# A change to a kernel

A Trainium2 kernel in raw Bass. Each change is traced through the code before it is run; then its result is given, and at the end why.

## The inputs

The reference program's inputs, by name, type and shape:

~~~text
dense_ctx: float32 [2048, 16]
ids: int32 [2048, 39]
tbl_0: float32 [12500, 16]
tbl_1: float32 [12500, 16]
tbl_2: float32 [12500, 16]
tbl_3: float32 [1250, 16]
tbl_4: float32 [1000, 16]
tbl_5: float32 [1000, 16]
tbl_6: float32 [125000, 16]
tbl_7: float32 [1000, 16]
tbl_8: float32 [125000, 16]
tbl_9: float32 [125000, 16]
tbl_10: float32 [125000, 16]
tbl_11: float32 [12500, 16]
tbl_12: float32 [1250, 16]
tbl_13: float32 [12500, 16]
tbl_14: float32 [1000, 16]
tbl_15: float32 [1250, 16]
tbl_16: float32 [1250, 16]
tbl_17: float32 [1250, 16]
tbl_18: float32 [125000, 16]
tbl_19: float32 [12500, 16]
tbl_20: float32 [1000, 16]
tbl_21: float32 [125000, 16]
tbl_22: float32 [125000, 16]
tbl_23: float32 [1250, 16]
tbl_24: float32 [125000, 16]
tbl_25: float32 [1000, 16]
tbl_26: float32 [1000, 16]
tbl_27: float32 [12500, 16]
tbl_28: float32 [1000, 16]
tbl_29: float32 [1000, 16]
tbl_30: float32 [12500, 16]
tbl_31: float32 [125000, 16]
tbl_32: float32 [1000, 16]
tbl_33: float32 [1250, 16]
tbl_34: float32 [1000, 16]
tbl_35: float32 [1000, 16]
tbl_36: float32 [1000, 16]
tbl_37: float32 [125000, 16]
tbl_38: float32 [1000, 16]
W_top1: float32 [272, 512]
b_top1: float32 [512]
W_top2: float32 [512, 256]
b_top2: float32 [256]
W_top3: float32 [256, 1]
L0_rec_W0: float32 [1521, 128]
L0_rec_W1: float32 [2496, 128]
L0_rec_W2: float32 [2496, 128]
L0_rec_b0: float32 [128]
L0_rec_b1: float32 [128]
L0_rec_b2: float32 [128]
~~~

## The kernel

This version passes the check below. Lines that stand in the diff are not repeated here, as marked.

~~~python
from contextlib import ExitStack
# ... lines 2 to 7 stand in the diff
AX = mybir.AxisListType
FIELDS, DIM, BATCH = 39, 16, 2048
P = 128
HALF = 64
TILE = 512
BLOCKS = BATCH // P
D_PER_TILE = TILE // P
TILES = DIM // D_PER_TILE
COLS = BATCH * DIM
SHIFTS = FIELDS // 2 + 1
PAIR_CHUNKS = 7
# ... lines 19 to 31 stand in the diff
            return ctx.enter_context(nc.sbuf_tensor(name, shape, dt))
        def sem(name):
            return ctx.enter_context(nc.semaphore(name))
        ident = sb("ident", [P, P])
        ids = sb("ids_block", [P, FIELDS], U32)
        rows = sb("embedding_rows", [P, FIELDS * DIM])
        x_out = sb("x_out", [FIELDS, 2, TILE])
# ... lines 39 to 71 stand in the diff
        top1_bank = bank[3:7]
        top2_bank = bank[0:2]
        y_bank = bank[7]
        x_rows = nc.dram_tensor("x_rows", [X_ROWS, COLS], F32, kind="Internal").ap()
        ident_zero = sem("ident_zero")
# ... lines 77 to 85 stand in the diff
        gathered = sem("rows_gathered")
        transposed = sem("x_transposed")
        x_copied = sem("x_copied")
# ... lines 89 to 104 stand in the diff
        top2_out = sem("top2_out")
        y_made = sem("y_made")
        y_copied = sem("y_copied")
        y_stored = sem("y_stored")
        block = ctx.enter_context(nc.Block())
        def over_blocks(eng, body):
            body(0)
            with eng.Fori(1, LAST) as b:
                body(b)
            body(LAST)
        def last(b):
            return isinstance(b, int) and b == LAST
        def first(b):
            return isinstance(b, int) and b == 0
# ... lines 119 to 124 stand in the diff
            pool.wait_ge(ident_zero, 1)
            pool.affine_select(out=ident[:, :], in_=ident[:, :], compare_op=ALU.not_equal, fill=1.0,
                               base=0, pattern=[[-1, P]], channel_multiplier=1).then_inc(ident_ready, 1)
            def gather(b):
                if not first(b):
                    pool.wait_ge(gathered, b * (FIELDS * 16))
                pool.dma_start(ids[:, :], t["ids"][bass.ds(b * P, P), :]).then_inc(ids_loaded, 16)
                pool.wait_ge(ids_loaded, b * 16 + 16)
                if not first(b):
                    pool.wait_ge(transposed, b * TILES)
                pool.sem_inc(ids_in_place, 1)
                for f in range(FIELDS):
                    pool.indirect_dma_start(
                        out=rows[:, f * DIM:(f + 1) * DIM], out_offset=None, in_=t["tbl"][f],
                        in_offset=bass.IndirectOffsetOnAxis(ap=ids[:, f:f + 1], axis=0),
                    ).then_inc(gathered, 16)
# ... lines 141 to 163 stand in the diff
                for odd in range(2):
                    sp.dma_start(x_wide[odd * HALF:(odd + 1) * HALF, j % 2, :, :],
                                 x_window(odd, 2, WIDE_CHUNKS, 0, col, lead=HALF)
# ... lines 167 to 253 stand in the diff
        def _(pe):
            def transposes(b, j):
                n = b * TILES + j
                if not (first(b) and j < 2):
                    pe.wait_ge(x_copied, n - 1)
                    pe.sem_inc(x_bank_free, 1)
                bank_ = x_bank[j % 2]
                by_d = rows[:, :].rearrange("p (f d) -> p d f", d=DIM)
                for k in range(D_PER_TILE):
# ... lines 263 to 290 stand in the diff
                        pe.wait_ge(gathered, b * (FIELDS * 16) + 2 * FIELDS * 16)
                    if j >= TILES // 2 and not last(b):
                        transposes(b + 1, 2 * j - TILES)
# ... lines 294 to 312 stand in the diff
            def top_layers23(q):
                pe.wait_ge(top1_out, 4 * q + 4)
                if q:
                    pe.wait_ge(top2_out, 2 * q)
                for m in range(TOP2 // P):
                    for k in range(TOP1 // P):
                        ins = nc.tensor.matmul(top2_bank[m][:, :], wt2[:, k, m * P:(m + 1) * P],
                                               act1[:, q % 2, k, :], start=(k == 0), stop=(k == TOP1 // P - 1))
                    ins.then_inc(top2_made, 1)
                pe.wait_ge(top2_out, 2 * q + 2)
                if q:
                    pe.wait_ge(y_copied, q)
                for k in range(TOP2 // P):
# ... lines 326 to 334 stand in the diff
            for q in range(groups):
                if q + 1 < groups:
                    top_layer1(q + 1)
# ... lines 338 to 344 stand in the diff
                if j >= 2:
                    act.wait_ge(x_stored[j - 2], b * 32 + 32)
                elif not first(b):
                    act.wait_ge(x_stored[j + 2], b * 32)
                nc.scalar.activation(x_out[:, j % 2, :], x_bank[j % 2][0:FIELDS, :], ACT.Copy).then_inc(x_copied, 1)
                act.wait_ge(x_copied, n + 1)
                col = b * (P * DIM) + j * TILE
# ... lines 352 to 385 stand in the diff
                    if q >= 2 and m == 0:
                        act.wait_ge(top2_made, 2 * (q - 1))
# ... lines 388 to 394 stand in the diff
                    finish_top1(q + 1)
                for m in range(TOP2 // P):
                    act.wait_ge(top2_made, 2 * q + m + 1)
                    if q and m == 0:
                        act.wait_ge(y_made, q)
                    nc.scalar.activation(act2[:, m, :], top2_bank[m][:, :], ACT.Relu,
                                         bias=bt2[:, m:m + 1]).then_inc(top2_out, 1)
                act.wait_ge(y_made, q + 1)
                nc.scalar.activation(y_row[:, q * TILE:(q + 1) * TILE], y_bank[0:1, :], ACT.Copy).then_inc(y_copied, 1)
def kernel(**inputs):
    import numpy as np
    import concourse.bacc as bacc
# ... lines 407 to 413 stand in the diff
        "ids": given["ids"],
        "dense": np.ascontiguousarray(given["dense_ctx"].T),
        "W0": W0[(f * FIELDS + partner).ravel()].reshape(shape),
        "W0_mirror": W0[(partner * FIELDS + f).ravel()].reshape(shape),
        "W1": given["L0_rec_W1"], "W2": given["L0_rec_W2"],
        "b0": given["L0_rec_b0"], "b1": given["L0_rec_b1"], "b2": given["L0_rec_b2"],
        "Wt1": given["W_top1"], "bt1": given["b_top1"], "Wt2": given["W_top2"], "bt2": given["b_top2"],
        "Wt3": given["W_top3"],
    }
    for i in range(FIELDS):
        arrays[f"tbl_{i}"] = given[f"tbl_{i}"]
    nc = bacc.Bacc("TRN2", target_bir_lowering=False, num_devices=1)
    t = {n: nc.dram_tensor(f"in_{n}", a.shape, mybir.dt.from_np(a.dtype), kind="ExternalInput").ap()
         for n, a in arrays.items()}
    t["ids"] = t["ids"].bitcast(U32)
    t["tbl"] = [t[f"tbl_{i}"] for i in range(FIELDS)]
    t["out"] = nc.dram_tensor("out_y", (BATCH, 1), F32, kind="ExternalOutput").ap()
    build(nc, t)
    r = run_bass_kernel_spmd(nc, [{f"in_{n}": a for n, a in arrays.items()}], core_ids=[0])
    return r.results[0]["out_y"]
~~~

## The check

Each version is built for the chip and then run in the instruction-level simulator with its race detector on. The run must end, and the outputs must be finite and agree with the reference within bounds. A version can fail by a data race, a semaphore race, a deadlock, NaN or inf, wrong values, a read of memory that it has not written, or a refusal by the build. The simulator fills memory that was never written with NaN and refuses most reads of bytes that still belong to an earlier tile.

## Change 1, to the kernel above

~~~diff
--- before.py
+++ after.py
@@ -2,6 +2,7 @@
 import concourse.bass as bass
 from concourse import mybir
 F32 = mybir.dt.float32
+F32R = mybir.dt.float32r
 U32 = mybir.dt.uint32
 ALU = mybir.AluOpType
 ACT = mybir.ActivationFunctionType
@@ -19,13 +20,34 @@
 PAIR_GROUPS = 3
 PAIR_ROWS = PAIR_GROUPS * FIELDS
 WIDE_CHUNKS = (FIELDS + 1) // 2
-X_ROWS = FIELDS + SHIFTS - 1
-WIDE_RING = 8
-PAIR_RING = 4
+X_ROWS = FIELDS + PAIR_GROUPS * PAIR_CHUNKS - 1
+UNIT = 2
+CHUNKS = (PAIR_CHUNKS, WIDE_CHUNKS, WIDE_CHUNKS)
+SPLIT = ((1,), (1, 4, 7), (1, 3, 5, 7))
+FULL_RING = 4
+SPLIT_RING = 2
 TOP1, TOP2, DENSE = 512, 256, 16
 LAST = BLOCKS - 1
 def pair_rows(c):
-    return PAIR_ROWS if c else 2 * FIELDS
+    return PAIR_ROWS if c < PAIR_CHUNKS - 1 else 2 * FIELDS
+def shift(c, g):
+    return 3 * c + (1, 0, 2)[g]
+def units(layer):
+    return [(u, u * UNIT, min(u * UNIT + UNIT, CHUNKS[layer])) for u in range(-(-CHUNKS[layer] // UNIT))]
+def is_split(layer, u):
+    return u in SPLIT[layer]
+def units_before(layer, u, split):
+    order = [(l, v) for l in (1, 0, 2) for v, _, _ in units(l)]
+    return sum(is_split(*x) == split for x in order[:order.index((layer, u))])
+def weight_slot(layer, c):
+    kind = is_split(layer, c // UNIT)
+    return sum(is_split(layer, k // UNIT) == kind for k in range(c))
+PER_TILE = {k: sum(is_split(l, u) == k for l in range(3) for u, _, _ in units(l)) for k in (False, True)}
+AHEAD = {k: sum(is_split(0, u) == k for u, _, _ in units(0)) for k in (False, True)}
+SPLIT_CHUNKS = [sum(is_split(l, c // UNIT) for c in range(CHUNKS[l])) for l in range(3)]
+FINISH2_AT, FINISH0_AT = 1, 1
+assert len(SPLIT[1]) > FINISH2_AT and len(SPLIT[2]) > FINISH0_AT
+assert TILES * PER_TILE[False] % FULL_RING == 0 and TILES * PER_TILE[True] % SPLIT_RING == 0
 def build(nc, t):
     with ExitStack() as ctx:
         def sb(name, shape, dt=F32):
@@ -39,33 +61,43 @@
         x_base = sb("x_base", [PAIR_ROWS, TILE])
         x_pairs = sb("x_pairs", [PAIR_ROWS, PAIR_CHUNKS, TILE])
         x_wide = sb("x_wide", [P, 2, WIDE_CHUNKS, TILE])
-        pair_z = sb("pair_products", [PAIR_ROWS, PAIR_RING, TILE])
-        wide_z = sb("wide_products", [P, WIDE_RING, TILE])
+        z_full = sb("z_full", [P, FULL_RING, UNIT, TILE])
+        z_split = sb("z_split", [P, SPLIT_RING, UNIT, TILE])
+        z_hi = sb("z_hi", [P, SPLIT_RING, UNIT, TILE], F32R)
+        z_lo = sb("z_lo", [P, SPLIT_RING, UNIT, TILE], F32R)
         h1 = sb("h1_twice", [P, TILE])
         h2 = sb("h2_twice", [P, TILE])
-        w0 = sb("w0", [PAIR_ROWS, PAIR_CHUNKS, P])
-        w0_mirror = sb("w0_mirror", [PAIR_ROWS, PAIR_CHUNKS, P])
-        w1 = sb("w1", [P, WIDE_CHUNKS, P])
-        w2 = sb("w2", [P, WIDE_CHUNKS, P])
+        w_full = [sb(f"w{l}_full", [P, CHUNKS[l] - SPLIT_CHUNKS[l], P]) for l in range(3)]
+        w_hi = [sb(f"w{l}_hi", [P, SPLIT_CHUNKS[l], P], F32R) for l in range(3)]
+        w_lo = [sb(f"w{l}_lo", [P, SPLIT_CHUNKS[l], P], F32R) for l in range(3)]
         b0 = sb("b0", [P, 1])
         b1 = sb("b1", [P, 1])
         b2 = sb("b2", [P, 1])
-        wt1 = sb("wt1", [P, 2, TOP1])
-        wt1_dense = sb("wt1_dense", [DENSE, TOP1])
-        wt2 = sb("wt2", [P, TOP1 // P, TOP2])
-        wt3 = sb("wt3", [P, TOP2 // P])
         bt1 = sb("bt1", [P, TOP1 // P])
         bt2 = sb("bt2", [P, TOP2 // P])
+        wt3 = sb("wt3", [P, TOP2 // P])
         direct01 = sb("direct01", [P, 2, TILE])
         direct2 = sb("direct2", [P, TILE])
-        part01 = sb("part01", [P, TILES, P])
-        part2 = sb("part2", [P, TILES, P])
+        part01 = sb("part01", [P, P])
+        part2 = sb("part2", [P, P])
         tower01 = sb("tower01", [P, BATCH])
         tower2 = sb("tower2", [P, BATCH])
-        dense = x_pairs[0:DENSE, 0:BATCH // TILE, :].rearrange("p a n -> p (a n)")
-        act1 = x_wide[:, 0, 0:2 * TOP1 // P, :].rearrange("p (s m) n -> p s m n", s=2)
-        act2 = x_wide[:, 0, 8:8 + TOP2 // P, :]
-        y_row = x_wide[0:1, 0, 12:16, :].rearrange("p a n -> p (a n)")
+        stage = x_wide[:, 1, :, :].rearrange("p c n -> p (c n)")
+        at = 0
+        w_raw = []
+        for l in range(3):
+            w_raw.append(stage[:, at:at + CHUNKS[l] * P].rearrange("p (c s) -> p c s", s=P))
+            at += CHUNKS[l] * P
+        w0_mirror = stage[:, at:at + PAIR_CHUNKS * P].rearrange("p (c s) -> p c s", s=P)
+        late = x_pairs[:, :, :].rearrange("p c n -> p (c n)")
+        wt1_dense = late[0:DENSE, 0:TOP1]
+        free = x_wide[:, 0, :, :].rearrange("p c n -> p (c n)")
+        wt1 = free[:, 0:2 * TOP1].rearrange("p (k s) -> p k s", k=2)
+        wt2 = free[:, 2 * TOP1:4 * TOP1].rearrange("p (k s) -> p k s", k=TOP1 // P)
+        dense = late[0:DENSE, TOP1:TOP1 + BATCH]
+        act1 = x_wide[:, 0, 4:12, :].rearrange("p (s m) n -> p s m n", s=2)
+        act2 = x_wide[:, 0, 12:12 + TOP2 // P, :]
+        y_row = x_wide[0:1, 0, 14:18, :].rearrange("p a n -> p (a n)")
         bank = [ctx.enter_context(nc.psum_tensor(f"bank{i}", [P, TILE], F32)) for i in range(8)]
         acc0, acc1, acc2 = bank[0:3]
         x_bank = bank[3:5]
@@ -77,9 +109,11 @@
         ident_ready = sem("ident_ready")
         cin_weights = sem("cin_weights_loaded")
         top_weights = sem("top_weights_loaded")
-        dense_loaded = sem("dense_loaded")
-        w0_ready = sem("w0_ready")
-        pad_ready = sem("pad_ready")
+        biases_loaded = sem("biases_loaded")
+        pad_zero = sem("pad_zero")
+        w0_added = sem("w0_added")
+        w_hi_made = sem("w_hi_made")
+        weights_ready = sem("weights_ready")
         ids_loaded = sem("ids_loaded")
         ids_in_place = sem("ids_in_place")
         x_bank_free = sem("x_bank_free")
@@ -89,16 +123,17 @@
         x_stored = [sem(f"x_stored{i}") for i in range(TILES)]
         pairs_loaded = sem("x_pairs_loaded")
         wide_loaded = [sem(f"x_wide_loaded{i}") for i in range(2)]
-        pair_made = sem("pair_products_made")
-        pair_used = sem("pair_products_used")
-        wide_made = sem("wide_products_made")
-        wide_used = sem("wide_products_used")
+        full_made = sem("full_units_made")
+        full_used = sem("full_units_used")
+        z_made = sem("split_z_made")
+        hi_made = sem("split_hi_made")
+        lo_made = sem("split_lo_made")
+        split_used = sem("split_units_used")
         out0 = sem("layer0_out")
         out1 = sem("layer1_out")
         out2 = sem("layer2_out")
-        part01_made = sem("part01_made")
-        part2_made = sem("part2_made")
-        tower_made = sem("tower_made")
+        sums01 = sem("tower01_sums")
+        sums2 = sem("tower2_sums")
         top1_made = sem("top1_made")
         top1_out = sem("top1_out")
         top2_made = sem("top2_made")
@@ -119,6 +154,22 @@
         def x_window(row, row_step, count, rows_in, col, lead=None):
             outer = [COLS, rows_in] if lead is None else [0, lead]
             return bass.AP(x_rows.tensor, row * COLS + col, [outer, [row_step * COLS, count], [1, TILE]])
+        def unit_no(b, j, layer, u):
+            kind = is_split(layer, u)
+            if layer == 0:
+                if first(b) and j == 0:
+                    return sum(is_split(0, v) == kind for v in range(u))
+                j = j - 1
+            n = AHEAD[kind] + j * PER_TILE[kind] + units_before(layer, u, kind)
+            return n if first(b) else b * (TILES * PER_TILE[kind]) + n
+        def slot(layer, j, u):
+            return unit_no(0, j, layer, u) % (SPLIT_RING if is_split(layer, u) else FULL_RING)
+        def wait_z_made(eng, b, j, layer):
+            u = units(layer)[-1][0]
+            eng.wait_ge(z_made if is_split(layer, u) else full_made, unit_no(b, j, layer, u) + 1)
+        def wait_accumulated(eng, b, j, layer):
+            u = units(layer)[-1][0]
+            eng.wait_ge(split_used if is_split(layer, u) else full_used, unit_no(b, j, layer, u) + 1)
         @block.gpsimd
         def _(pool):
             pool.memset(ident[:, :], 0.0).then_inc(ident_zero, 1)
@@ -141,23 +192,32 @@
             over_blocks(pool, gather)
         @block.sync
         def _(sp):
-            sp.dma_start(w0[:, :, :], t["W0"].rearrange("c r s -> r c s")).then_inc(cin_weights, 16)
-            sp.dma_start(w0_mirror[:, :, :], t["W0_mirror"].rearrange("c r s -> r c s")).then_inc(cin_weights, 16)
+            sp.wait_ge(pad_zero, 1)
+            sp.dma_start(w_raw[0][0:PAIR_ROWS, :, :], t["W0"].rearrange("c r s -> r c s")).then_inc(cin_weights, 16)
+            mirror = t["W0_mirror"].rearrange("c r s -> r c s")
+            for g in (0, 2):
+                part = slice(g * FIELDS, (g + 1) * FIELDS)
+                sp.dma_start(w0_mirror[part, 0, :], mirror[part, 0, :]).then_inc(cin_weights, 16)
+            sp.dma_start(w0_mirror[0:PAIR_ROWS, 1:PAIR_CHUNKS, :],
+                         mirror[:, 1:PAIR_CHUNKS, :]).then_inc(cin_weights, 16)
             full = (WIDE_CHUNKS - 1) * P
-            for w, src in ((w1, t["W1"]), (w2, t["W2"])):
+            for w, src in ((w_raw[1], t["W1"]), (w_raw[2], t["W2"])):
                 sp.dma_start(w[:, 0:WIDE_CHUNKS - 1, :],
                              src[0:full, :].rearrange("(c r) s -> r c s", r=P)).then_inc(cin_weights, 16)
                 sp.dma_start(w[0:HALF, WIDE_CHUNKS - 1, :], src[full:full + HALF, :]).then_inc(cin_weights, 16)
             for b, src in ((b0, t["b0"]), (b1, t["b1"]), (b2, t["b2"])):
-                sp.dma_start(b[:, :], src.rearrange("(p o) -> p o", o=1)).then_inc(cin_weights, 16)
+                sp.dma_start(b[:, :], src.rearrange("(p o) -> p o", o=1)).then_inc(biases_loaded, 16)
+            with nc.allow_non_contiguous_dma(reason="a few hundred words, once"):
+                for dst, src in ((wt3, t["Wt3"].rearrange("(k r) o -> r (k o)", r=P)),
+                                 (bt1, t["bt1"].rearrange("(k r) -> r k", r=P)),
+                                 (bt2, t["bt2"].rearrange("(k r) -> r k", r=P))):
+                    sp.dma_start(dst[:, :], src).then_inc(biases_loaded, 16)
             def load_pairs(b, j, col):
                 sp.wait_ge(x_stored[j], b * 32 + 32)
                 for g in range(PAIR_GROUPS):
                     part = slice(g * FIELDS, (g + 1) * FIELDS)
                     sp.dma_start(x_base[part, :], x_rows[0:FIELDS, bass.ds(col, TILE)]).then_inc(pairs_loaded, 16)
-                    c = 0 if g < 2 else 1
-                    sp.dma_start(x_pairs[part, c:PAIR_CHUNKS, :],
-                                 x_window(3 * c + 1 - g, 3, PAIR_CHUNKS - c, FIELDS, col)
+                    sp.dma_start(x_pairs[part, :, :], x_window(shift(0, g), 3, PAIR_CHUNKS, FIELDS, col)
                                  ).then_inc(pairs_loaded, 16)
             def load_wide(b, j, col):
                 sp.wait_ge(x_stored[j], b * 32 + 32)
@@ -167,87 +227,125 @@
                                  ).then_inc(wide_loaded[j % 2], 16)
             load_pairs(0, 0, 0)
             load_wide(0, 0, 0)
-            for w in range(2):
-                sp.dma_start(wt1[:, w, :], t["Wt1"][w * P:(w + 1) * P, :]).then_inc(top_weights, 16)
-            sp.dma_start(wt1_dense[:, :], t["Wt1"][2 * P:2 * P + DENSE, :]).then_inc(top_weights, 16)
-            sp.dma_start(wt2[:, :, :], t["Wt2"].rearrange("(k r) s -> r k s", r=P)).then_inc(top_weights, 16)
-            for dst, src in ((wt3, t["Wt3"].rearrange("(k r) o -> r (k o)", r=P)),
-                             (bt1, t["bt1"].rearrange("(k r) -> r k", r=P)),
-                             (bt2, t["bt2"].rearrange("(k r) -> r k", r=P))):
-                with nc.allow_non_contiguous_dma(reason="a few hundred words, once"):
-                    sp.dma_start(dst[:, :], src).then_inc(top_weights, 16)
             def loads(b):
                 for j in range(TILES):
                     nb, nj = (b, j + 1) if j + 1 < TILES else (b + 1, 0)
                     if last(b) and j + 1 == TILES:
                         continue
                     col = b * (P * DIM) + (j + 1) * TILE
-                    sp.wait_ge(pair_made, b * (TILES * PAIR_CHUNKS) + (j + 1) * PAIR_CHUNKS)
+                    wait_z_made(sp, b, j, 0)
                     load_pairs(nb, nj, col)
-                    if not (first(b) and j == 0):
-                        sp.wait_ge(wide_made, b * (TILES * 2 * WIDE_CHUNKS) + j * 2 * WIDE_CHUNKS)
+                    if j:
+                        wait_z_made(sp, b, j - 1, 2)
+                    elif not first(b):
+                        wait_z_made(sp, b - 1, TILES - 1, 2)
+                    else:
+                        sp.wait_ge(weights_ready, 1)
                     load_wide(nb, nj, col)
             over_blocks(sp, loads)
-            sp.wait_ge(pair_made, BLOCKS * TILES * PAIR_CHUNKS)
-            sp.dma_start(dense, t["dense"]).then_inc(dense_loaded, 16)
+            wait_z_made(sp, LAST, TILES - 1, 0)
+            sp.dma_start(dense, t["dense"]).then_inc(top_weights, 16)
+            sp.dma_start(wt1_dense, t["Wt1"][2 * P:2 * P + DENSE, :]).then_inc(top_weights, 16)
+            wait_z_made(sp, LAST, TILES - 2, 2)
+            sp.dma_start(wt1, t["Wt1"][0:2 * P, :].rearrange("(k r) s -> r k s", r=P)).then_inc(top_weights, 16)
+            sp.dma_start(wt2, t["Wt2"].rearrange("(k r) s -> r k s", r=P)).then_inc(top_weights, 16)
             sp.wait_ge(y_copied, BATCH // TILE)
             sp.dma_start(t["out"].rearrange("b o -> o b"), y_row).then_inc(y_stored, 16)
             sp.wait_ge(y_stored, 16)
         @block.vector
         def _(dve):
-            nc.vector.memset(w1[HALF:P, WIDE_CHUNKS - 1, :], 0.0).then_inc(pad_ready, 1)
-            nc.vector.memset(w2[HALF:P, WIDE_CHUNKS - 1, :], 0.0).then_inc(pad_ready, 1)
-            dve.wait_ge(cin_weights, 16 * 9)
-            nc.vector.tensor_tensor(w0[0:FIELDS, 0, :], w0[0:FIELDS, 0, :], w0_mirror[0:FIELDS, 0, :], ALU.add)
-            nc.vector.tensor_tensor(w0[:, 1:PAIR_CHUNKS, :], w0[:, 1:PAIR_CHUNKS, :],
-                                    w0_mirror[:, 1:PAIR_CHUNKS, :], ALU.add).then_inc(w0_ready, 1)
-            def pair_products(b, j):
-                base = b * (TILES * PAIR_CHUNKS) + j * PAIR_CHUNKS
-                dve.wait_ge(pairs_loaded, b * (TILES * 96) + (j + 1) * 96)
-                for c in range(PAIR_CHUNKS):
-                    n = j * PAIR_CHUNKS + c
-                    if not (first(b) and n < PAIR_RING):
-                        dve.wait_ge(pair_used, base + c + 1 - PAIR_RING)
-                    r = pair_rows(c)
-                    nc.vector.tensor_tensor(pair_z[0:r, n % PAIR_RING, :], x_base[0:r, :], x_pairs[0:r, c, :],
-                                            ALU.mult).then_inc(pair_made, 1)
-            def wide_products(b, j, layer, h):
-                for c in range(WIDE_CHUNKS):
-                    n = (2 * j + layer - 1) * WIDE_CHUNKS + c
-                    if not (first(b) and n < WIDE_RING):
-                        dve.wait_ge(wide_used, b * (TILES * 2 * WIDE_CHUNKS) + n + 1 - WIDE_RING)
-                    nc.vector.tensor_tensor(wide_z[:, n % WIDE_RING, :], x_wide[:, j % 2, c, :], h[:, :],
-                                            ALU.mult).then_inc(wide_made, 1)
+            nc.vector.memset(w0_mirror[:, 0, :], 0.0)
+            nc.vector.memset(w_raw[1][HALF:P, WIDE_CHUNKS - 1, :], 0.0)
+            nc.vector.memset(w_raw[2][HALF:P, WIDE_CHUNKS - 1, :], 0.0).then_inc(pad_zero, 1)
+            dve.wait_ge(cin_weights, 16 * 8)
+            dve.wait_ge(pad_zero, 1)
+            r = slice(0, PAIR_ROWS)
+            nc.vector.tensor_tensor(w_raw[0][r, :, :], w_raw[0][r, :, :], w0_mirror[r, :, :],
+                                    ALU.add).then_inc(w0_added, 1)
+            dve.wait_ge(w0_added, 1)
+            hi_steps = 0
+            for layer in range(3):
+                r = slice(0, P if layer else PAIR_ROWS)
+                for u, c0, c1 in units(layer):
+                    s0 = weight_slot(layer, c0)
+                    s1 = s0 + c1 - c0
+                    raw = w_raw[layer][r, c0:c1, :]
+                    if not is_split(layer, u):
+                        nc.vector.tensor_copy(w_full[layer][r, s0:s1, :], raw)
+                        continue
+                    hi, lo = w_hi[layer][r, s0:s1, :], w_lo[layer][r, s0:s1, :]
+                    nc.vector.tensor_copy(hi, raw).then_inc(w_hi_made, 1)
+                    hi_steps += 1
+                    dve.wait_ge(w_hi_made, hi_steps)
+                    nc.vector.tensor_tensor(lo, raw, hi.bitcast(F32), ALU.subtract)
+            nc.vector.memset(part01[:, :], 0.0).then_inc(weights_ready, 1)
+            def make_z(b, j, layer, u, c0, c1, h):
+                r = slice(0, P if layer else PAIR_ROWS)
+                n = unit_no(b, j, layer, u)
+                ring, made = (z_split, z_made) if is_split(layer, u) else (z_full, full_made)
+                if is_split(layer, u):
+                    if not (first(b) and n < SPLIT_RING):
+                        dve.wait_ge(hi_made, n + 1 - SPLIT_RING)
+                elif not (first(b) and n < FULL_RING):
+                    dve.wait_ge(full_used, n + 1 - FULL_RING)
+                fields = x_wide[r, j % 2, c0:c1, :] if layer else x_pairs[r, c0:c1, :]
+                nc.vector.tensor_tensor(ring[r, slot(layer, j, u), 0:c1 - c0, :], fields,
+                                        h[r, :].unsqueeze(1).to_broadcast([r.stop, c1 - c0, TILE]),
+                                        ALU.mult).then_inc(made, 1)
+            def make_lo(b, j, layer, u, c0, c1):
+                r = slice(0, P if layer else PAIR_ROWS)
+                n = unit_no(b, j, layer, u)
+                dve.wait_ge(hi_made, n + 1)
+                if not (first(b) and n < SPLIT_RING):
+                    dve.wait_ge(split_used, n + 1 - SPLIT_RING)
+                k, m = slot(layer, j, u), slice(0, c1 - c0)
+                nc.vector.tensor_tensor(z_lo[r, k, m, :], z_split[r, k, m, :], z_hi[r, k, m, :].bitcast(F32),
+                                        ALU.subtract).then_inc(lo_made, 1)
+            def products(b, j, layer, h, owed=None):
+                for unit in units(layer):
+                    make_z(b, j, layer, *unit, h)
+                    if owed:
+                        make_lo(*owed)
+                    owed = (b, j, layer, *unit) if is_split(layer, unit[0]) else None
+                return owed
+            def sum_tile(source, part, tower, b, j, made):
+                by_row = source.rearrange("p (d b) -> p b d", b=P)
+                block_ = tower[:, bass.ds(b * P, P)]
+                if j == 0:
+                    nc.vector.tensor_reduce(block_, by_row, AX.X, ALU.add).then_inc(made, 1)
+                    return
+                nc.vector.tensor_reduce(part[:, :], by_row, AX.X, ALU.add).then_inc(made, 1)
+                dve.wait_ge(made, b * (2 * TILES - 1) + 2 * j)
+                nc.vector.tensor_tensor(block_, block_, part[:, :], ALU.add).then_inc(made, 1)
             def sum_layer2(b, j):
                 dve.wait_ge(out2, b * TILES + j + 1)
-                nc.vector.tensor_reduce(part2[:, j % TILES, :], direct2[:, :].rearrange("p (d b) -> p b d", b=P),
-                                        AX.X, ALU.add).then_inc(part2_made, 1)
-                if j % TILES == TILES - 1:
-                    dve.wait_ge(part2_made, b * TILES + j + 1)
-                    at = b * P if j > 0 else b * P - P
-                    nc.vector.tensor_reduce(tower2[:, bass.ds(at, P)], part2[:, :, :].rearrange("p j b -> p b j"),
-                                            AX.X, ALU.add).then_inc(tower_made, 1)
-            pair_products(0, 0)
+                sum_tile(direct2[:, :], part2, tower2, b, j, sums2)
+            def sum_layers01(b, j):
+                dve.wait_ge(out0, b * (3 * TILES) + 3 * j + 3)
+                dve.wait_ge(out1, b * (3 * TILES) + 3 * j + 3)
+                sum_tile(direct01[:, j % 2, :], part01, tower01, b, j, sums01)
+            dve.wait_ge(pairs_loaded, 96)
+            products(0, 0, 0, x_base)
             def body(b):
                 for j in range(TILES):
                     t3 = b * (3 * TILES) + 3 * j
                     dve.wait_ge(out0, t3 + 2)
                     dve.wait_ge(wide_loaded[j % 2], b * (TILES * 16) + (j // 2 + 1) * 32)
-                    wide_products(b, j, 1, h1)
+                    owed = products(b, j, 1, h1)
                     if not (last(b) and j + 1 == TILES):
-                        pair_products(b, j + 1)
-                    if not (first(b) and j == 0):
+                        dve.wait_ge(pairs_loaded, b * (TILES * 96) + (j + 2) * 96)
+                        owed = products(b, j + 1, 0, x_base, owed)
+                    if owed:
+                        make_lo(*owed)
+                    if j:
                         sum_layer2(b, j - 1)
+                    elif not first(b):
+                        sum_layer2(b - 1, TILES - 1)
                     dve.wait_ge(out1, t3 + 2)
-                    wide_products(b, j, 2, h2)
-                    dve.wait_ge(out0, t3 + 3)
-                    dve.wait_ge(out1, t3 + 3)
-                    nc.vector.tensor_reduce(part01[:, j, :],
-                                            direct01[:, j % 2, :].rearrange("p (d b) -> p b d", b=P),
-                                            AX.X, ALU.add).then_inc(part01_made, 1)
-                dve.wait_ge(part01_made, b * TILES + TILES)
-                nc.vector.tensor_reduce(tower01[:, bass.ds(b * P, P)], part01[:, :, :].rearrange("p j b -> p b j"),
-                                        AX.X, ALU.add).then_inc(tower_made, 1)
+                    owed = products(b, j, 2, h2)
+                    if owed:
+                        make_lo(*owed)
+                    sum_layers01(b, j)
             over_blocks(dve, body)
             sum_layer2(LAST, TILES - 1)
         @block.tensor
@@ -263,28 +361,37 @@
                     ins = nc.tensor.transpose(bank_[0:FIELDS, k * P:(k + 1) * P],
                                               by_d[:, j * D_PER_TILE + k, :], ident[:, :])
                 ins.then_inc(transposed, 1)
-            def layer0(b, j):
-                base = b * (TILES * PAIR_CHUNKS) + j * PAIR_CHUNKS
-                if not (first(b) and j == 0):
-                    pe.wait_ge(out0, b * (3 * TILES) + 3 * j)
-                for c in range(PAIR_CHUNKS):
-                    r = pair_rows(c)
-                    pe.wait_ge(pair_made, base + c + 1)
-                    nc.tensor.matmul(acc0[:, :], w0[0:r, c, :], pair_z[0:r, (j * PAIR_CHUNKS + c) % PAIR_RING, :],
-                                     start=(c == 0), stop=(c == PAIR_CHUNKS - 1)).then_inc(pair_used, 1)
-            def wide_layer(b, j, layer, w, acc):
-                for c in range(WIDE_CHUNKS):
-                    n = (2 * j + layer - 1) * WIDE_CHUNKS + c
-                    pe.wait_ge(wide_made, b * (TILES * 2 * WIDE_CHUNKS) + n + 1)
-                    nc.tensor.matmul(acc[:, :], w[:, c, :], wide_z[:, n % WIDE_RING, :],
-                                     start=(c == 0), stop=(c == WIDE_CHUNKS - 1)).then_inc(wide_used, 1)
+            def contract(b, j, layer, acc):
+                end = CHUNKS[layer] - 1
+                for u, c0, c1 in units(layer):
+                    n, k = unit_no(b, j, layer, u), slot(layer, j, u)
+                    rows_of = [P if layer else pair_rows(c) for c in range(c0, c1)]
+                    if not is_split(layer, u):
+                        pe.wait_ge(full_made, n + 1)
+                        for c in range(c0, c1):
+                            r = rows_of[c - c0]
+                            ins = nc.tensor.matmul(acc[:, :], w_full[layer][0:r, weight_slot(layer, c), :],
+                                                   z_full[0:r, k, c - c0, :], start=(c == 0), stop=(c == end))
+                        ins.then_inc(full_used, 1)
+                        continue
+                    pe.wait_ge(hi_made, n + 1)
+                    for c in range(c0, c1):
+                        r = rows_of[c - c0]
+                        for w in (w_hi, w_lo):
+                            nc.tensor.matmul(acc[:, :], w[layer][0:r, weight_slot(layer, c), :],
+                                             z_hi[0:r, k, c - c0, :], start=(c == 0 and w is w_hi), stop=False)
+                    pe.wait_ge(lo_made, n + 1)
+                    for c in range(c0, c1):
+                        r = rows_of[c - c0]
+                        ins = nc.tensor.matmul(acc[:, :], w_hi[layer][0:r, weight_slot(layer, c), :],
+                                               z_lo[0:r, k, c - c0, :], start=False, stop=(c == end))
+                    ins.then_inc(split_used, 1)
             pe.wait_ge(ident_ready, 1)
             pe.wait_ge(gathered, FIELDS * 16)
             for j in range(TILES):
                 transposes(0, j)
-            pe.wait_ge(w0_ready, 1)
-            layer0(0, 0)
-            pe.wait_ge(pad_ready, 2)
+            pe.wait_ge(weights_ready, 1)
+            contract(0, 0, 0, acc0)
             def body(b):
                 for j in range(TILES):
                     if j == TILES // 2 and not last(b):
@@ -294,19 +401,20 @@
                         transposes(b + 1, 2 * j - TILES + 1)
                     if not (first(b) and j == 0):
                         pe.wait_ge(out1, b * (3 * TILES) + 3 * j)
-                    wide_layer(b, j, 1, w1, acc1)
+                    contract(b, j, 1, acc1)
                     if not (last(b) and j + 1 == TILES):
-                        layer0(b, j + 1)
+                        pe.wait_ge(out0, b * (3 * TILES) + 3 * j + 3)
+                        contract(b, j + 1, 0, acc0)
                     if not (first(b) and j == 0):
                         pe.wait_ge(out2, b * TILES + j)
-                    wide_layer(b, j, 2, w2, acc2)
+                    contract(b, j, 2, acc2)
             over_blocks(pe, body)
             def top_layer1(q):
                 if q:
                     pe.wait_ge(top1_out, 4 * q)
                 for m in range(TOP1 // P):
-                    for k, (w, x) in enumerate(((wt1[:, 0, :], tower01), (wt1[:, 1, :], tower2),
-                                                (wt1_dense[:, :], dense))):
+                    for k, (w, x) in enumerate(((wt1[:, 0, :], tower01[:, :]), (wt1_dense, dense),
+                                                (wt1[:, 1, :], tower2[:, :]))):
                         ins = nc.tensor.matmul(top1_bank[m][:, :], w[:, m * P:(m + 1) * P],
                                                x[:, q * TILE:(q + 1) * TILE], start=(k == 0), stop=(k == 2))
                     ins.then_inc(top1_made, 1)
@@ -326,9 +434,10 @@
                     ins = nc.tensor.matmul(y_bank[0:1, :], wt3[:, k:k + 1], act2[:, k, :],
                                            start=(k == 0), stop=(k == TOP2 // P - 1))
                 ins.then_inc(y_made, 1)
-            pe.wait_ge(top_weights, 16 * 7)
-            pe.wait_ge(dense_loaded, 16)
-            pe.wait_ge(tower_made, 2 * BLOCKS)
+            pe.wait_ge(biases_loaded, 16 * 6)
+            pe.wait_ge(top_weights, 16 * 4)
+            pe.wait_ge(sums01, BLOCKS * (2 * TILES - 1))
+            pe.wait_ge(sums2, BLOCKS * (2 * TILES - 1))
             pe.wait_ge(x_copied, BLOCKS * TILES)
             groups = BATCH // TILE
             top_layer1(0)
@@ -338,7 +447,6 @@
                 top_layers23(q)
         @block.scalar
         def _(act):
-            act.wait_ge(cin_weights, 16 * 9)
             def store_x(b, j):
                 n = b * TILES + j
                 act.wait_ge(transposed, n + 1)
@@ -352,34 +460,63 @@
                 act.dma_start(x_rows[0:FIELDS, bass.ds(col, TILE)], x_out[:, j % 2, :]).then_inc(x_stored[j], 16)
                 act.dma_start(x_rows[FIELDS:X_ROWS, bass.ds(col, TILE)],
                               x_out[0:X_ROWS - FIELDS, j % 2, :]).then_inc(x_stored[j], 16)
+            def round_z(b, j, layer, u):
+                (_, c0, c1), r = units(layer)[u], slice(0, P if layer else PAIR_ROWS)
+                n, k, m = unit_no(b, j, layer, u), slot(layer, j, u), slice(0, c1 - c0)
+                act.wait_ge(z_made, n + 1)
+                if not (first(b) and n < SPLIT_RING):
+                    act.wait_ge(split_used, n + 1 - SPLIT_RING)
+                nc.scalar.activation(z_hi[r, k, m, :], z_split[r, k, m, :], ACT.Copy).then_inc(hi_made, 1)
             def finish_layer(acc, bias, h, direct, done):
                 low, high = slice(0, HALF), slice(HALF, P)
                 nc.scalar.activation(h[low, :], acc[low, :], ACT.Relu, bias=bias[low, :]).then_inc(done, 1)
                 nc.scalar.activation(h[high, :], acc[low, :], ACT.Relu, bias=bias[low, :]).then_inc(done, 1)
                 nc.scalar.activation(direct, acc[high, :], ACT.Relu, bias=bias[high, :]).then_inc(done, 1)
             def finish0(b, j):
-                act.wait_ge(pair_used, b * (TILES * PAIR_CHUNKS) + (j + 1) * PAIR_CHUNKS)
-                if not (first(b) and j < 2):
-                    act.wait_ge(part01_made, b * TILES + j - 1)
+                wait_accumulated(act, b, j, 0)
+                if j >= 2:
+                    act.wait_ge(sums01, b * (2 * TILES - 1) + (2 * j - 3))
+                elif not first(b):
+                    act.wait_ge(sums01, b * (2 * TILES - 1) + (2 * j - 2))
                 finish_layer(acc0, b0, h1, direct01[0:HALF, j % 2, :], out0)
+            def finish1(b, j):
+                wait_accumulated(act, b, j, 1)
+                finish_layer(acc1, b1, h2, direct01[HALF:P, j % 2, :], out1)
+            def finish2(b, j):
+                wait_accumulated(act, b, j, 2)
+                if j:
+                    act.wait_ge(sums2, b * (2 * TILES - 1) + (2 * j - 1))
+                elif not first(b):
+                    act.wait_ge(sums2, b * (2 * TILES - 1))
+                nc.scalar.activation(direct2[:, :], acc2[:, :], ACT.Relu, bias=b2[:, :]).then_inc(out2, 1)
+            act.wait_ge(biases_loaded, 16 * 6)
             for j in range(TILES):
                 store_x(0, j)
+            for u in SPLIT[0]:
+                round_z(0, 0, 0, u)
             finish0(0, 0)
             def body(b):
                 for j in range(TILES):
-                    if j >= TILES // 2 and not last(b):
-                        store_x(b + 1, 2 * j - TILES)
-                        store_x(b + 1, 2 * j - TILES + 1)
-                    done = b * (TILES * 2 * WIDE_CHUNKS) + 2 * j * WIDE_CHUNKS
-                    act.wait_ge(wide_used, done + WIDE_CHUNKS)
-                    finish_layer(acc1, b1, h2, direct01[HALF:P, j % 2, :], out1)
+                    for i, u in enumerate(SPLIT[1]):
+                        if i == FINISH2_AT:
+                            if j:
+                                finish2(b, j - 1)
+                            elif not first(b):
+                                finish2(b - 1, TILES - 1)
+                            if j >= TILES // 2 and not last(b):
+                                store_x(b + 1, 2 * j - TILES)
+                                store_x(b + 1, 2 * j - TILES + 1)
+                        round_z(b, j, 1, u)
                     if not (last(b) and j + 1 == TILES):
-                        finish0(b, j + 1)
-                    act.wait_ge(wide_used, done + 2 * WIDE_CHUNKS)
-                    if not (first(b) and j == 0):
-                        act.wait_ge(part2_made, b * TILES + j)
-                    nc.scalar.activation(direct2[:, :], acc2[:, :], ACT.Relu, bias=b2[:, :]).then_inc(out2, 1)
+                        for u in SPLIT[0]:
+                            round_z(b, j + 1, 0, u)
+                    finish1(b, j)
+                    for i, u in enumerate(SPLIT[2]):
+                        if i == FINISH0_AT and not (last(b) and j + 1 == TILES):
+                            finish0(b, j + 1)
+                        round_z(b, j, 2, u)
             over_blocks(act, body)
+            finish2(LAST, TILES - 1)
             def finish_top1(q):
                 for m in range(TOP1 // P):
                     act.wait_ge(top1_made, 4 * q + m + 1)
@@ -388,7 +525,6 @@
                     nc.scalar.activation(act1[:, q % 2, m, :], top1_bank[m][:, :], ACT.Relu,
                                          bias=bt1[:, m:m + 1]).then_inc(top1_out, 1)
             groups = BATCH // TILE
-            act.wait_ge(top_weights, 16 * 7)
             finish_top1(0)
             for q in range(groups):
                 if q + 1 < groups:
@@ -407,7 +543,7 @@
     from concourse.bass_utils import run_bass_kernel_spmd
     given = {k: np.ascontiguousarray(v) for k, v in inputs.items()}
     c, g, f = np.meshgrid(np.arange(PAIR_CHUNKS), np.arange(PAIR_GROUPS), np.arange(FIELDS), indexing="ij")
-    partner = (f + 3 * c + 1 - g) % FIELDS
+    partner = (f + np.vectorize(shift)(c, g)) % FIELDS
     shape = (PAIR_CHUNKS, PAIR_ROWS, P)
     W0 = given["L0_rec_W0"]
     arrays = {
~~~

### Trace

1. Inventory, in diff order.
   - Constants: `F32R`, `X_ROWS` = 39+21-1 = 59, `UNIT`, `CHUNKS` = (7, 20, 20), `SPLIT`, rings of 4 (full) and 2 (split), and the numbering helpers.
   - Buffers: `z_full`, `z_split`, `z_hi`, `z_lo`, `w_full`/`w_hi`/`w_lo`. Raw weights are staged in `x_wide[:, 1]`. Top weights move onto `x_pairs` and `x_wide[:, 0]`. `part01`/`part2` shrink.
   - Semaphores: `biases_loaded`, `pad_zero`, `w0_added`, `w_hi_made`, `weights_ready`, `full_made/used`, `z_made`, `hi_made`, `lo_made`, `split_used`, `sums01`, `sums2`.
   - `unit_no`, `slot` and two wait helpers.
   - Sync: weight loads, window loads, late top loads.
   - Vector: weight split, `make_z`, `make_lo`, sums.
   - Tensor: `contract`, top waits.
   - Scalar: `round_z`, `finish0/1/2`.
   - Host: `partner` uses `shift`.

2. Space. Bytes per partition:
   - ident, ids, rows and x_out: 512+156+2496+4096 = 7260.
   - x_base, x_pairs and x_wide: 2048+14336+81920, giving 105564.
   - z buffers: 16384+3*8192 = 40960, giving 146524.
   - h: 4096, giving 150620.
   - weights: 15872+8192+8192, giving 182876.
   - small tensors: 44, giving 182920.
   - direct and part: 7168, giving 190088.
   - towers: 16384, giving 206472.
   The Trainium skill's SBUF page gives about 208 KiB usable. That leaves about 6,300 bytes.

3. Weights. Does staging collide with a window load? The stage needs 54*128 = 6912 of 10240 words in slot 1. The first load into slot 1 is tile 1, behind `sp.wait_ge(weights_ready, 1)`. `cin_weights` receives 1+2+1+4 = 8 DMAs and the wait is `16 * 8`. The unloaded mirror rows, group 1 of chunk 0, are zeroed by `memset(w0_mirror[:, 0, :], 0.0)`, and sync waits on `pad_zero` before it loads. `lo` reads `hi` after `dve.wait_ge(w_hi_made, hi_steps)`. Each byte has a writer before its reader.

4. Shifts. `shift(c, g)` gives 1,0,2 for c=0 and 19,18 for the 78 rows used at c=6. Shifts 0..19 each appear once. The largest window row is 2+18+38 = 58, below 59. The field pairs of layer 0 are kept.

5. Unit counts. Layer 0 has 4 units: split {1}, 3 full. Layer 1 has 10: split {1,4,7}, 7 full. Layer 2 has 10: split {1,3,5,7}, 6 full. So `PER_TILE` is 16 full and 8 split; `AHEAD` is 3 and 1. There are 4 tiles per block and 16 blocks. 64 and 32 units divide by the rings.

6. Numbering, first trip. The prologue makes full units 0,1,2 and split unit 0. Tile 0 layer 1 full: 3+0..6 = 3..9. Tile 1 layer 0: 3+7 = 10..12. Tile 0 layer 2: 13..18. Tile 1 layer 1 begins at 3+16 = 19. Contiguous.

7. Middle trip, block 1. At b=0, j=3 the next layer 0 is called as `(b, j + 1)`, that is (0, 4): 3+48+7 = 58..60. Layer 2 takes 61..66. Block 1 layer 1 begins at 64+3 = 67. Slots come from the same formula with b=0 and j=4, so 58 % 4 = 2 on both engines. The numbers and slots agree.

8. Buffer reuse. May `make_z` overwrite `z_split` while `make_lo` of the unit two back still reads it? Split units are never adjacent, and `owed` is settled after the next `make_z`, so the earlier `make_lo` is issued before the `make_z` of the split unit between; ScalarE's `round_z` waits on that unit's `z_made`, and VectorE waits on its `hi_made` in `make_lo` before it overwrites. ScalarE's read is covered by `hi_made`. `z_hi` and `z_lo` both wait on `split_used`. The ring is protected in steady state.

9. Last trip: does the numbering survive b=15, j=3? All three engines skip the next layer 0: `if not (last(b) and j + 1 == TILES)` guards `products(b, j + 1, 0, ...)`, `contract(b, j + 1, 0, acc0)` and the `SPLIT[0]` rounding. Yet `unit_no` for layer 2 adds `units_before(2, u, kind)`, whose order `(1, 0, 2)` always counts layer 0. No term in `unit_no` tests `last(b)`.

10. Values there. The full units made after layer 1 of tile 3 number 15*64+3+48+7 = 1018. Layer 2 unit 0 gets n = 960+3+48+10 = 1021. TensorE executes `pe.wait_ge(full_made, n + 1)`, needing 1022.
    - VectorE, unit 0: waits `full_used` >= 1021+1-4 = 1018, which is met once layer 1 is contracted. It makes the unit, so `full_made` = 1019.
    - VectorE, unit 1 (split): n = 480+1+24+4 = 509. It waits `hi_made` >= 508. The rounds so far are 480+1+24+3 = 508, so it is met; `z_made` becomes 509.
    - VectorE, unit 2: n = 1022, waits `full_used` >= 1019. TensorE has used 1018 and is stopped at 1022.
    - ScalarE, `round_z(15, 3, 2, 1)`: waits `z_made` >= 510, and the count is 509.
    All three stop and none can advance another.

11. Cross-check by totals. 64 tiles times (3+7+6) gives 1024 full units in the whole run. The final `wait_accumulated(act, LAST, 3, 2)` asks n+1 = 960+3+48+10+5+1 = 1027. That value is never reached, even if the rings did not block.

12. Could something fail earlier? `pairs_loaded` is 96 per tile and waited at `(j + 2) * 96`. `sums01` rises by 7 per block; the add waits `b * 7 + 2 * j` after its reduce. `finish0` of tile 4 waits for 5, which covers tile 2's add. Biases: 6 DMAs and `16 * 6`; top weights: 4 and `16 * 4`. ScalarE's order of rounds (layer 1, layer 0, layer 2) matches VectorE's, and `finish0(b, j + 1)` waits on products and sums already issued. No earlier cycle appears.

13. Legality. The new rounding writes and the matmul operands are `F32R` in SBUF, with `F32` bitcasts only on reads. Both operands of each split matmul are `F32R`. The Trainium skill names float32r matmuls and states no rule against mixing them with fp32 matmuls in one accumulation group. This remains a small uncertainty about the build.

14. Weighing. The decisive fault is the numbering of layer 2 in the last tile, which counts three full units and one split unit that every engine skips. It holds on every schedule. No race or NaN source was found before it. The forecast is that the run stops in block 15, tile 3, layer 2, with VectorE, ScalarE and TensorE waiting on one another.

Verdict before the run: it deadlocks (chance of passing: 3 in 100).

### Result

The version deadlocked.

~~~text
DeadlockException: Deadlock detected!
simulate(): machine quiescent with 41 timeline(s) still parked — deadlock:
  core 0 I-1986: parked on SemWait { wait: SyncWait { sync_type: semaphore, id: 123, ant_name: Some("full_units_used"), wait_mode: sem_ge_imm, wait_value: Some(1019), wait_reg: None }, receive_overhead_ns: 7 }
  core 0 I-3648: parked on SemWait { wait: SyncWait { sync_type: semaphore, id: 122, ant_name: Some("full_units_made"), wait_mode: sem_ge_imm, wait_value: Some(1022), wait_reg: None }, receive_overhead_ns: 29 }
~~~

## Trying a fix

Steps 9 and 10 found this fault: `full_units_used` 1019 is VectorE's wait, `full_units_made` 1022 TensorE's; only two of 41 parked timelines are printed. A repair can drop the skipped layer 0 units from the last tile's numbers and its ring slots alike, so that the ring waits do not protect other slots.

~~~diff
--- before.py
+++ after.py
@@ -162,7 +162,10 @@
                 j = j - 1
             n = AHEAD[kind] + j * PER_TILE[kind] + units_before(layer, u, kind)
+            if last(b) and j == TILES - 1 and layer == 2:
+                n -= AHEAD[kind]
             return n if first(b) else b * (TILES * PER_TILE[kind]) + n
-        def slot(layer, j, u):
-            return unit_no(0, j, layer, u) % (SPLIT_RING if is_split(layer, u) else FULL_RING)
+        def slot(b, layer, j, u):
+            at_block = b if last(b) else 0
+            return unit_no(at_block, j, layer, u) % (SPLIT_RING if is_split(layer, u) else FULL_RING)
         def wait_z_made(eng, b, j, layer):
             u = units(layer)[-1][0]
@@ -290,5 +293,5 @@
                     dve.wait_ge(full_used, n + 1 - FULL_RING)
                 fields = x_wide[r, j % 2, c0:c1, :] if layer else x_pairs[r, c0:c1, :]
-                nc.vector.tensor_tensor(ring[r, slot(layer, j, u), 0:c1 - c0, :], fields,
+                nc.vector.tensor_tensor(ring[r, slot(b, layer, j, u), 0:c1 - c0, :], fields,
                                         h[r, :].unsqueeze(1).to_broadcast([r.stop, c1 - c0, TILE]),
                                         ALU.mult).then_inc(made, 1)
@@ -299,5 +302,5 @@
                 if not (first(b) and n < SPLIT_RING):
                     dve.wait_ge(split_used, n + 1 - SPLIT_RING)
-                k, m = slot(layer, j, u), slice(0, c1 - c0)
+                k, m = slot(b, layer, j, u), slice(0, c1 - c0)
                 nc.vector.tensor_tensor(z_lo[r, k, m, :], z_split[r, k, m, :], z_hi[r, k, m, :].bitcast(F32),
                                         ALU.subtract).then_inc(lo_made, 1)
@@ -365,5 +368,5 @@
                 end = CHUNKS[layer] - 1
                 for u, c0, c1 in units(layer):
-                    n, k = unit_no(b, j, layer, u), slot(layer, j, u)
+                    n, k = unit_no(b, j, layer, u), slot(b, layer, j, u)
                     rows_of = [P if layer else pair_rows(c) for c in range(c0, c1)]
                     if not is_split(layer, u):
@@ -463,5 +466,5 @@
             def round_z(b, j, layer, u):
                 (_, c0, c1), r = units(layer)[u], slice(0, P if layer else PAIR_ROWS)
-                n, k, m = unit_no(b, j, layer, u), slot(layer, j, u), slice(0, c1 - c0)
+                n, k, m = unit_no(b, j, layer, u), slot(b, layer, j, u), slice(0, c1 - c0)
                 act.wait_ge(z_made, n + 1)
                 if not (first(b) and n < SPLIT_RING):
~~~

Layer 2 of the last tile now starts at full unit 1018 and split unit 508, and its last wait asks 1024, the true total. Slots follow the same numbers on all engines, so the reuse waits cover the right occupants. Blocks before the last keep their numbers, since `last(b)` is false there. The remaining risk is a fault in the top layers, which the deadlock hid; their counts and regions of `x_wide` and `x_pairs` look consistent. Chance of passing: 88 in 100.

The patched version passed the check.

The run confirms that the reduced numbers, with slots that follow them, let the last block and the top layers finish with outputs in bounds; the patched version was not run on a chip. The patch cures the fault and gives up neither an overlap nor a part of the change. The two parts of the patch, the numbers in `unit_no` and the slots, were run only together, so the run does not show that the second is needed.

## Why change 1 failed

The deciding rule comes from the code and the message: a `wait_ge` above every increment that can still arrive never ends. A chip would hang as well (not run).

Before the change, layer 0 had its own counts, `pair_made` and `pair_used`, while layers 1 and 2 shared `wide_made` and `wide_used`. Leaving out a layer 0 at the end therefore shifted no number of layer 2. The change counts all three layers together by kind of unit, so the skipped layer 0 leaves a gap.

The trace in hindsight. The forecast was right. Steps 9 and 10 decided it: "No term in `unit_no` tests `last(b)`", and the arithmetic that follows from it. The counts of steps 10 and 11 and the 206472 bytes of step 2 hold when recounted. The doubt in step 13 about `F32R` and fp32 matmuls in one group is settled for the builder and simulator, since the patched version keeps those lines and passed; the chip remains untested.

To carry over. When semaphore targets come from a closed formula that runs ahead into the next tile, recount the last tile, where a guard drops that work, and compare the formula with the increments actually issued. If the numbering is then shifted by an amount that the ring size does not divide, the slot index must shift with it, unless another wait already shows the ring's earlier units used.
